# Turning the attention output into channel-major layout: Vector block transposes, SBUF regrouping DMAs and a GpSimd residual add in place of the per-chunk TensorE transposes

A Trainium2 kernel in raw Bass, reviewed for correctness before it was run.

## The reference

~~~python
import numpy as np
import jax
import jax.numpy as jnp
def _softmax(x, axis=-1):
    return jax.nn.softmax(x, axis=axis)
def _gelu(x):
    return jax.nn.gelu(x, approximate=True)
def _silu(x):
    return jax.nn.silu(x)
def _sigmoid(x):
    return jax.nn.sigmoid(x)
def _layernorm(x, axis=-1, eps=1e-5):
    m = jnp.mean(x, axis=axis, keepdims=True)
    v = jnp.var(x, axis=axis, keepdims=True)
    return (x - m) / jnp.sqrt(v + eps)
def _scatter_add(tgt, idx, src, axis=0):
    return tgt.at[idx].add(src)
def _segment_sum(src, seg, n):
    return jax.ops.segment_sum(src, seg, n)
kernel_name = 'mk_conv_preact_d1_conv_nchw256_61aab5'
def setup_inputs(seed: int = 0):
    np.random.seed(seed)
    _w = jnp.asarray
    def _rec_inputs():
        import jax
        import jax.numpy as jnp
        _gk = jax.random.key(seed)
        x = -0.0002928 + 1 * jax.random.normal(jax.random.fold_in(_gk, 1), (4, 256, 64, 64), jnp.float32)
        return x
    x = _rec_inputs()
    def _L0_conv_setup():
        import jax, jax.numpy as jnp
        import numpy as np
        B, C, H, W = (4, 256, 64, 64)
        CQ = C // 4
        key = jax.random.key(seed)
        k1, k2, k3, k4, k5 = jax.random.split(key, 5)
        x = jax.random.normal(k1, (B, C, H, W), dtype=jnp.float32)
        Wq = jax.random.normal(k2, (CQ, C), dtype=jnp.float32) * (1.0 / np.sqrt(C))
        Wk = jax.random.normal(k3, (CQ, C), dtype=jnp.float32) * (1.0 / np.sqrt(C))
        Wv = jax.random.normal(k4, (C, C), dtype=jnp.float32) * (1.0 / np.sqrt(C))
        gamma = jax.random.normal(k5, (1,), dtype=jnp.float32)
        return {'x': x, 'Wq': Wq, 'Wk': Wk, 'Wv': Wv, 'gamma': gamma}
    _L0_conv_all = _L0_conv_setup()
    _L0_conv_in = {k: v for k, v in _L0_conv_all.items() if k in ('Wq', 'Wk', 'Wv', 'gamma', )}
    del _L0_conv_all
    return {
        "x": x,
        "L0_conv_Wq": _L0_conv_in["Wq"],
        "L0_conv_Wk": _L0_conv_in["Wk"],
        "L0_conv_Wv": _L0_conv_in["Wv"],
        "L0_conv_gamma": _L0_conv_in["gamma"],
    }
def reference(x, L0_conv_Wq, L0_conv_Wk, L0_conv_Wv, L0_conv_gamma):
    import jax
    import jax.numpy as jnp
    def _L0_conv_ref(x, Wq, Wk, Wv, gamma):
        import jax, jax.numpy as jnp
        import numpy as np
        B, C, H, W = (4, 256, 64, 64)
        CQ = C // 4
        size = x.shape
        xf = x.reshape(size[0], size[1], -1)
        f = jnp.einsum('qc,bcn->bqn', Wq, xf)
        g = jnp.einsum('qc,bcn->bqn', Wk, xf)
        h = jnp.einsum('vc,bcn->bvn', Wv, xf)
        scores = jnp.einsum('bqn,bqm->bnm', f, g)
        beta = jax.nn.softmax(scores, axis=1)
        o = jnp.einsum('bvn,bnm->bvm', h, beta)
        out = gamma[0] * o + xf
        return out.reshape(size)
    def _gn(v, G=32, eps=1e-5):
        B_, C_, H_, W_ = v.shape
        g = v.reshape(B_, G, C_ // G, H_, W_)
        m = jnp.mean(g, axis=(2, 3, 4), keepdims=True)
        s = jnp.var(g, axis=(2, 3, 4), keepdims=True)
        return ((g - m) / jnp.sqrt(s + eps)).reshape(v.shape)
    def _ln_c(v, eps=1e-6):
        m = jnp.mean(v, axis=1, keepdims=True)
        s = jnp.var(v, axis=1, keepdims=True)
        return (v - m) / jnp.sqrt(s + eps)
    def _ln_t(v, eps=1e-5):
        m = jnp.mean(v, axis=-1, keepdims=True)
        s = jnp.var(v, axis=-1, keepdims=True)
        return (v - m) / jnp.sqrt(s + eps)
    def _to_tokens(v):
        B_, C_, H_, W_ = v.shape
        return v.reshape(B_, C_, H_ * W_).transpose(0, 2, 1)
    def _from_tokens(t, like):
        B_, C_, H_, W_ = like.shape
        return t.transpose(0, 2, 1).reshape(B_, C_, H_, W_)
    x = x + _L0_conv_ref(_gn(x), L0_conv_Wq, L0_conv_Wk, L0_conv_Wv, L0_conv_gamma)
    return x
_drawn_inputs = setup_inputs
def setup_inputs(seed=0):
    import zlib
    import numpy as np
    out = dict(_drawn_inputs(seed))
    spreads = {}
    factors = {}
    for name, (base, spread) in spreads.items():
        noise = np.random.default_rng([zlib.crc32(name.encode()), seed]).standard_normal(out[name].shape)
        drawn = base * np.exp(spread * noise) if base else spread * noise
        out[name] = jnp.asarray(drawn.astype(out[name].dtype))
    for name, factor in factors.items():
        out[name] = (out[name] * factor).astype(out[name].dtype)
    return out
~~~

## The kernel before

This version passed the check below.

~~~python
import concourse.bass as bass
from concourse import mybir
from contextlib import ExitStack
def groupnorm_attention(nc, x, wqT, wkT, wvT, gamma, out):
    f32, f16, i32 = mybir.dt.float32, mybir.dt.float16, mybir.dt.int32
    ALU, ACT, AX = mybir.AluOpType, mybir.ActivationFunctionType, mybir.AxisListType
    BATCH, C, N = x.shape
    P = 128
    H = C // P
    CQ = wqT.shape[1]
    M = 256
    CPB = N // M
    K = BATCH * CPB
    T = N // P
    GT = 4
    G = T // GT
    GW = GT * M
    MB2 = M // P
    RING = 4
    FGW = 512
    NFG = N // FGW
    NPC = 4
    PC = N // NPC
    VW = C + 2 + C
    VL0 = C + 2
    GN = 8
    NG = 32 // GN
    EPS = 1e-5
    SHIFT = 8.0
    RSQRT_GUESS = 0x5F3759DF
    COEF = 22
    COEF_VAR = 10
    SUB_LEAD = 4
    EXP_LEAD = 3
    FG_FIRST = CPB - 3
    V_FIRST = CPB - 1
    STAT_FIRST = 1
    VARS_AT = 5
    ROOTS_AT = 6
    NORM_FIRST = 7
    assert 2 * CQ == P and C == H * P and G == NFG == 8 and MB2 == 2 and CPB == 16
    FG_AT = {(FG_FIRST, 3 + i): i for i in range(5)} | {(FG_FIRST + 1, 3 + i): 5 + i for i in range(3)}
    V_AT = {(V_FIRST, 3 + i): i for i in range(4)}
    V_LATE = {(0, 3 + i): 4 + i for i in range(4)}
    xv = x.rearrange("b (h p) n -> b p h n", p=P)
    ov = out.rearrange("b (h p) n -> b p h n", p=P)
    with ExitStack() as ctx:
        def sb(name, shape, dt):
            return ctx.enter_context(nc.sbuf_tensor(name, shape, dt))
        def sem(name):
            return ctx.enter_context(nc.semaphore(name))
        F1 = sb("F1", [P, N], f16)
        G1 = sb("G1", [P, N], f16)
        GL = sb("GL", [P, N], f16)
        V = sb("V", [P, T * VW], f16)
        XH = sb("XH", [P, H, N], f16)
        XL = sb("XL", [P, H, N], f16)
        wqk = sb("wqk", [P, H, P], f32)
        wv = sb("wv", [P, H, C], f32)
        wqkh = sb("wqkh", [P, H, P], f16)
        wqkl = sb("wqkl", [P, H, P], f16)
        wvh = sb("wvh", [P, H, C], f16)
        wvl = sb("wvl", [P, H, C], f16)
        gam = sb("gam", [P, 1], f32)
        ident = sb("ident", [P, P], f32)
        SC = sb("SC", [P, 2 * T * M], f32)
        x0 = SC[:, T * M:2 * T * M].rearrange("p (h n) -> p h n", h=H)
        PH = sb("PH", [P, RING, GW], f16)
        PL = sb("PL", [P, RING, GW], f16)
        OSB = sb("OSB", [P, MB2, C], f32)
        RES = sb("RES", [P, 2, H, M], f32)
        xin = sb("xin", [P, H, PC], f32)
        xres = sb("xres", [P, H, M], f32)
        MX = sb("MX", [P, 2 * M], f32)
        mxc = sb("mxc", [P, MB2], f32)
        rden = sb("rden", [P, MB2], f32)
        stats = sb("stats", [P, H, NPC * 2, 6], f32)
        mv = sb("mv", [P, H, 2], f32)
        cm = sb("cm", [P, 32], f32)
        cv = sb("cv", [P, 32], f32)
        tm = sb("tm", [P, NG, GN], f32)
        tv = sb("tv", [P, NG, GN], f32)
        gmean = sb("gmean", [P, NG], f32)
        gvar = sb("gvar", [P, NG], f32)
        gr = sb("gr", [P, NG], f32)
        gt = sb("gt", [P, NG], f32)
        bm = sb("bm", [P, NG, GN], f32)
        br = sb("br", [P, NG, GN], f32)
        nmean = sb("nmean", [P, 32], f32)
        nrstd = sb("nrstd", [P, 32], f32)
        rscale = sb("rscale", [P, 2, H], f32)
        rbias = sb("rbias", [P, 2, H], f32)
        O = ctx.enter_context(nc.psum_tensor("O", [P, 2, MB2, 512], f32))
        S = ctx.enter_context(nc.psum_tensor("S", [P, GW], f32))
        XM = ctx.enter_context(nc.psum_tensor("XM", [P, 512], f32))
        MB = ctx.enter_context(nc.psum_tensor("MB", [P, 512], f32))
        w_in = sem("w_in")
        x0_in = [sem(f"x0_in{i}") for i in range(NPC)]
        xin_in = sem("xin_in")
        xres_in = sem("xres_in")
        out_stored = [sem("out_stored0"), sem("out_stored1")]
        consts = sem("consts")
        w_split = sem("w_split")
        w_hi = sem("w_hi")
        xin_read = sem("xin_read")
        x0_measured = sem("x0_measured")
        coef_step = sem("coef_step")
        coefs_ready = sem("coefs_ready")
        res_coefs = sem("res_coefs")
        xn_ready = sem("xn_ready")
        xh_ready = sem("xh_ready")
        xl_ready = [sem("xl_ready0"), sem("xl_ready1")]
        fg_ready = sem("fg_ready")
        fg_hi = sem("fg_hi")
        fg_done = sem("fg_done")
        v_ready = sem("v_ready")
        v_hi = sem("v_hi")
        v_done = sem("v_done")
        s_ready = sem("s_ready")
        s_stored = sem("s_stored")
        s_maxed = sem("s_maxed")
        mx_turned = sem("mx_turned")
        mxc_ready = sem("mxc_ready")
        mb_ready = sem("mb_ready")
        sub_ready = sem("sub_ready")
        exp_done = sem("exp_done")
        pl_ready = sem("pl_ready")
        weighed = sem("weighed")
        rden_ready = sem("rden_ready")
        osb_ready = sem("osb_ready")
        ot_ready = sem("ot_ready")
        res_ready = sem("res_ready")
        out_ready = sem("out_ready")
        block = ctx.enter_context(nc.Block())
        def sc(s):
            k, g = divmod(s, G)
            first = (k % 2) * T * M + g * GW
            return SC[:, first:first + GW]
        def piece(p):
            return slice(p * PC, (p + 1) * PC)
        def late_values(k, g):
            b, j = divmod(k, CPB)
            if (j, g) in V_AT and b + 1 < BATCH:
                return (b + 1) * G + V_AT[j, g]
            if (j, g) in V_LATE and b > 0:
                return b * G + V_LATE[j, g]
            return None
        def next_fg(k, g):
            b, j = divmod(k, CPB)
            if (j, g) in FG_AT and b + 1 < BATCH:
                return (b + 1) * NFG + FG_AT[j, g]
            return None
        @block.sync
        def _(sp):
            for q in range(NPC):
                sp.dma_start(x0[:, :, piece(q)], xv[0, :, :, piece(q)]).then_inc(x0_in[q], 16)
            sp.dma_start(wqk[:, :, 0:CQ], wqT.rearrange("(h p) q -> p h q", p=P)).then_inc(w_in, 16)
            sp.dma_start(wqk[:, :, CQ:P], wkT.rearrange("(h p) q -> p h q", p=P)).then_inc(w_in, 16)
            sp.dma_start(wv[:, :, :], wvT.rearrange("(h p) v -> p h v", p=P)).then_inc(w_in, 16)
            sp.dma_start(gam[:, :], gamma).then_inc(w_in, 16)
            def residual_input(k):
                b, j = divmod(k, CPB)
                sp.dma_start(xres[:, :, :], xv[b, :, :, j * M:(j + 1) * M]).then_inc(xres_in, 16)
            def store(k):
                b, j = divmod(k, CPB)
                sp.wait_ge(out_ready, k + 1)
                sp.dma_start(ov[b, :, :, j * M:(j + 1) * M], RES[:, k % 2, :, :]).then_inc(out_stored[k % 2], 16)
            def load(b, p):
                sp.dma_start(xin[:, :, :], xv[b, :, :, piece(p)]).then_inc(xin_in, 16)
            residual_input(0)
            for k in range(K):
                b, j = divmod(k, CPB)
                if k > 0:
                    store(k - 1)
                if k + 1 < K:
                    sp.wait_ge(res_ready, k + 1)
                    residual_input(k + 1)
                if b + 1 < BATCH:
                    p = j - STAT_FIRST + 1
                    if 0 <= p < NPC:
                        if p > 0:
                            sp.wait_ge(xin_read, b * NPC + p)
                        elif b > 0:
                            sp.wait_ge(xl_ready[1], NPC * (b + 1))
                            sp.wait_ge(xl_ready[0], NPC * (b + 1))
                        load(b + 1, p)
                    p = j - NORM_FIRST + 1
                    if j == STAT_FIRST + NPC - 1:
                        sp.wait_ge(xin_read, (b + 1) * NPC)
                        load(b + 1, 0)
                    elif 0 < p < NPC:
                        sp.wait_ge(xl_ready[1], NPC * (b + 1) + p)
                        load(b + 1, p)
            store(K - 1)
            for parity in range(2):
                sp.wait_ge(out_stored[parity], 16 * K // 2)
        @block.gpsimd
        def _(pool):
            pool.memset(V[:, :].rearrange("p (t w) -> p t w", w=VW)[:, :, C:C + 1], 1.0).then_inc(consts, 1)
            pool.memset(ident[:, :], 0.0).then_inc(consts, 1)
            pool.wait_ge(consts, 2)
            pool.affine_select(out=ident[:, :], in_=ident[:, :], compare_op=ALU.not_equal, fill=1.0,
                               base=0, pattern=[[-1, P]], channel_multiplier=1).then_inc(consts, 1)
            for q in range(NPC):
                pool.wait_ge(xh_ready, 2 * q + 2)
                pool.tensor_tensor(XL[:, 1, piece(q)], x0[:, 1, piece(q)], XH[:, 1, piece(q)],
                                   ALU.subtract).then_inc(xl_ready[1], 1)
            def low_weights(s):
                pool.wait_ge(exp_done, s + 1)
                pool.tensor_tensor(PL[:, s % RING, :], sc(s), PH[:, s % RING, :], ALU.subtract).then_inc(pl_ready, 1)
            def residual(k):
                b = k // CPB
                pool.wait_ge(res_coefs, b + 1)
                pool.wait_ge(xres_in, 16 * (k + 1))
                if k >= 2:
                    pool.wait_ge(out_stored[k % 2], 16 * (k // 2))
                for h in range(H):
                    r = pool.tensor_scalar(RES[:, k % 2, h, :], xres[:, h, :], rscale[:, b % 2, h:h + 1],
                                           rbias[:, b % 2, h:h + 1], ALU.mult, ALU.add)
                r.then_inc(res_ready, 1)
            def low_input(b, p):
                for h in range(H):
                    pool.wait_ge(xh_ready, 2 * (NPC * b + p) + h + 1)
                    pool.tensor_tensor(XL[:, h, piece(p)], xin[:, h, :], XH[:, h, piece(p)],
                                       ALU.subtract).then_inc(xl_ready[h], 1)
            for s in range(EXP_LEAD):
                low_weights(s)
            for n in range(K * G):
                k, g = divmod(n, G)
                b, j = divmod(k, CPB)
                if n + EXP_LEAD < K * G:
                    low_weights(n + EXP_LEAD)
                if g == 4:
                    residual(k)
                if g == 6 and b + 1 < BATCH and NORM_FIRST <= j < NORM_FIRST + NPC:
                    low_input(b + 1, j - NORM_FIRST)
        @block.tensor
        def _(pe):
            mm = nc.tensor.matmul
            def project_fg(u, o):
                b, i = divmod(u, NFG)
                for h in range(H):
                    pe.wait_ge(xl_ready[h], b * NPC + i // 2 + 1)
                n = slice(i * FGW, (i + 1) * FGW)
                for h in range(H):
                    mm(o, wqkh[:, h, :], XH[:, h, n], start=h == 0, stop=False)
                    mm(o, wqkl[:, h, :], XH[:, h, n], start=False, stop=False)
                    m = mm(o, wqkh[:, h, :], XL[:, h, n], start=False, stop=h == H - 1)
                m.then_inc(fg_ready, 1)
            def project_v(u, pair):
                g = u % G
                for i in range(GT):
                    t = g * GT + i
                    o = O[:, pair, i // 2, (i % 2) * C:(i % 2 + 1) * C]
                    for h in range(H):
                        xh, xl = XH[:, h, t * P:(t + 1) * P], XL[:, h, t * P:(t + 1) * P]
                        mm(o, xh, wvh[:, h, :], start=h == 0, stop=False)
                        mm(o, xh, wvl[:, h, :], start=False, stop=False)
                        m = mm(o, xl, wvh[:, h, :], start=False, stop=h == H - 1)
                m.then_inc(v_ready, 1)
            def scores(q):
                k, g = divmod(q, G)
                cols = slice((k % CPB) * M, (k % CPB + 1) * M)
                if q > 0:
                    pe.wait_ge(s_stored, q)
                for i in range(GT):
                    f = F1[:, (g * GT + i) * P:(g * GT + i + 1) * P]
                    mm(S[:, i * M:(i + 1) * M], f, G1[:, cols], start=True, stop=False)
                    m = mm(S[:, i * M:(i + 1) * M], f, GL[:, cols], start=False, stop=True)
                m.then_inc(s_ready, 1)
            def weigh(n):
                k, g = divmod(n, G)
                pe.wait_ge(pl_ready, n + 1)
                for i in range(GT):
                    t = g * GT + i
                    vh = V[:, t * VW:t * VW + C + 1]
                    vl = V[:, t * VW + VL0:t * VW + VL0 + C]
                    for m in range(MB2):
                        o = O[:, k % 2, m, :]
                        cols = slice(i * M + m * P, i * M + (m + 1) * P)
                        mm(o[:, 0:C + 1], PH[:, n % RING, cols], vh, start=t == 0, stop=False)
                        mm(o[:, 0:C], PH[:, n % RING, cols], vl, start=False, stop=False)
                        w = mm(o[:, 0:C + 1], PL[:, n % RING, cols], vh, start=False, stop=t == T - 1)
                w.then_inc(weighed, 1)
            def turn_maxima(c, bank):
                pe.wait_ge(s_maxed, 2 * G * (c + 1))
                for m in range(MB2):
                    for half in range(2):
                        r = nc.tensor.transpose(bank[:, m * M + half * P:m * M + (half + 1) * P],
                                                MX[:, half * M + m * P:half * M + (m + 1) * P], ident[:, :])
                r.then_inc(mx_turned, 1)
            def spread_maxima(c):
                pe.wait_ge(mxc_ready, c + 1)
                if c > 0:
                    pe.wait_ge(sub_ready, c * G)
                for m in range(MB2):
                    r = nc.tensor.transpose(MB[:, m * P:(m + 1) * P], mxc[:, m:m + 1].to_broadcast([P, P]),
                                            ident[:, :])
                r.then_inc(mb_ready, 1)
            def turn_output(k):
                pe.wait_ge(osb_ready, MB2 * (k + 1))
                for h in range(H):
                    for m in range(MB2):
                        r = nc.tensor.transpose(O[:, k % 2, 0, h * M + m * P:h * M + (m + 1) * P],
                                                OSB[:, m, h * P:(h + 1) * P], ident[:, :])
                r.then_inc(ot_ready, 1)
            pe.wait_ge(consts, 3)
            pe.wait_ge(w_split, 2)
            for i in range(NFG + 3):
                if i < NFG:
                    if i >= 4:
                        pe.wait_ge(fg_done, i - 3)
                    project_fg(i, O[:, i // 2 % 2, i % 2, :])
                if i >= 3:
                    pe.wait_ge(fg_done, i - 2)
                    scores(i - 3)
            for g in range(G):
                scores(G + g)
                if g == 1:
                    turn_maxima(0, O[:, 0, 1, :])
                    pe.wait_ge(mxc_ready, 1)
                if g == 3:
                    spread_maxima(0)
                if g >= 2:
                    pe.wait_ge(v_done, g - 1 if g < G - 1 else g)
                project_v(g, (g + 1) % 2 if g < G - 1 else 1)
            for n in range(K * G):
                k, g = divmod(n, G)
                b = k // CPB
                if g == 4 and k + 1 < K:
                    spread_maxima(k + 1)
                if k + 2 < K:
                    nb, i = divmod(k + 2, CPB)
                    if i == 0:
                        pe.wait_ge(fg_done, nb * NFG + g + 1)
                    scores(n + 2 * G)
                if g == 2:
                    if k > 0:
                        turn_output(k - 1)
                    elif k == 0:
                        pe.wait_ge(v_done, G)
                    if k + 1 < K:
                        turn_maxima(k + 1, O[:, (k + 1) % 2, 1, :])
                u = next_fg(k, g)
                if u is not None:
                    pe.wait_ge(out_ready, k)
                    pe.wait_ge(mxc_ready, k + 2)
                    pe.wait_ge(fg_done, u - 1)
                    project_fg(u, O[:, (k + 1) % 2, u % 2, :])
                u = late_values(k, g)
                if u is not None:
                    pe.wait_ge(out_ready, k)
                    pe.wait_ge(mxc_ready, k + 2)
                    pe.wait_ge(v_done, u)
                    project_v(u, (k + 1) % 2)
                if g == 0:
                    if k >= 2:
                        pe.wait_ge(out_ready, k - 1)
                    pe.wait_ge(mxc_ready, k + 1)
                    if k % CPB in (FG_FIRST + 1, FG_FIRST + 2):
                        pe.wait_ge(fg_done, min(b + 1, BATCH - 1) * NFG + (5 if k % CPB == FG_FIRST + 1 else 8))
                if g == 0 and k % CPB == 0:
                    pe.wait_ge(v_done, b * G + len(V_AT) if b else G - 1)
                if g == 0 and k % CPB == 1:
                    pe.wait_ge(v_done, (b + 1) * G)
                if b > 0 and k % CPB == 0 and g >= len(V_AT):
                    pe.wait_ge(v_done, b * G + g + 1)
                weigh(n)
            turn_output(K - 1)
        @block.scalar
        def _(act):
            def store(q):
                act.wait_ge(s_ready, q + 1)
                if q >= 2 * G:
                    act.wait_ge(pl_ready, q - 2 * G + 1)
                nc.scalar.activation(sc(q), S[:, :], ACT.Copy).then_inc(s_stored, 1)
            def exps(s):
                act.wait_ge(sub_ready, s + 1)
                if s >= RING:
                    act.wait_ge(weighed, s - RING + 1)
                nc.scalar.activation(PH[:, s % RING, :], sc(s), ACT.Exp, bias=SHIFT)
                nc.scalar.activation(sc(s), sc(s), ACT.Exp, bias=SHIFT).then_inc(exp_done, 1)
            def round_fg(u, o):
                n = slice(u % NFG * FGW, (u % NFG + 1) * FGW)
                act.wait_ge(fg_ready, u + 1)
                nc.scalar.copy(F1[0:CQ, n], o[0:CQ, :])
                nc.scalar.copy(G1[CQ:P, n], o[CQ:P, :])
                nc.scalar.copy(G1[0:CQ, n], o[CQ:P, :]).then_inc(fg_hi, 1)
            def round_v(u, pair):
                first = u % G * GT * VW
                vh = V[:, first:first + GT * VW].rearrange("p (t w) -> p t w", w=VW)[:, :, 0:C]
                act.wait_ge(v_ready, u + 1)
                nc.scalar.copy(vh, O[:, pair, :, :].rearrange("p m (t c) -> p (m t) c", c=C)).then_inc(v_hi, 1)
            act.wait_ge(w_in, 64)
            nc.scalar.copy(wqkh[:, :, :], wqk[:, :, :])
            nc.scalar.copy(wvh[:, :, :], wv[:, :, :]).then_inc(w_hi, 1)
            for q in range(NPC):
                act.wait_ge(xn_ready, q + 1)
                for h in range(H):
                    nc.scalar.copy(XH[:, h, piece(q)], x0[:, h, piece(q)]).then_inc(xh_ready, 1)
            for i in range(NFG + 3):
                if i < NFG:
                    round_fg(i, O[:, i // 2 % 2, i % 2, :])
                if i >= 3:
                    store(i - 3)
            for g in range(G):
                if g == 0:
                    for h in range(H):
                        act.wait_ge(xl_ready[h], NPC)
                store(G + g)
                round_v(g, (g + 1) % 2 if g < G - 1 else 1)
                if g >= G - EXP_LEAD:
                    exps(g - G + EXP_LEAD)
            for n in range(K * G):
                k, g = divmod(n, G)
                b, j = divmod(k, CPB)
                if k + 2 < K:
                    store(n + 2 * G)
                u = next_fg(k, g)
                if u is not None:
                    round_fg(u, O[:, (k + 1) % 2, u % 2, :])
                u = late_values(k, g)
                if u is not None:
                    round_v(u, (k + 1) % 2)
                if n + EXP_LEAD < K * G:
                    exps(n + EXP_LEAD)
                if g == 6 and b + 1 < BATCH and NORM_FIRST <= j < NORM_FIRST + NPC:
                    p = j - NORM_FIRST
                    act.wait_ge(xn_ready, (b + 1) * NPC + p + 1)
                    for h in range(H):
                        nc.scalar.copy(XH[:, h, piece(p)], xin[:, h, :]).then_inc(xh_ready, 1)
        @block.vector
        def _(dve):
            ve = nc.vector
            def stepper(n, before):
                done = [before]
                def step(ins):
                    done[0] += 1
                    ins.then_inc(coef_step, 1)
                    dve.wait_ge(coef_step, n * COEF + done[0])
                return step, done
            def group_variances(n):
                step, done = stepper(n, 0)
                for h in range(H):
                    last = ve.bn_aggr(mv[:, h, :], stats[:, h, :, :].rearrange("p a b -> p (a b)"))
                step(last)
                ve.tensor_copy(cm[:, 0:H], mv[:, :, 0])
                step(ve.tensor_copy(cv[:, 0:H], mv[:, :, 1]))
                flat = "p a b -> p (a b)"
                ve.transpose(tm[:, :, :].rearrange(flat), cm[:, :])
                step(ve.transpose(tv[:, :, :].rearrange(flat), cv[:, :]))
                step(ve.tensor_reduce(gmean[:, :], tm[:, :, :], axis=AX.X, op=ALU.add))
                step(ve.tensor_scalar(gmean[:, :], gmean[:, :], 1.0 / GN, None, ALU.mult))
                spread = gmean[:, :].unsqueeze(2).to_broadcast([P, NG, GN])
                ve.tensor_copy(bm[:, :, :], spread)
                step(ve.tensor_tensor(tm[:, :, :], tm[:, :, :], spread, ALU.subtract))
                step(ve.tensor_tensor(tm[:, :, :], tm[:, :, :], tm[:, :, :], ALU.mult))
                step(ve.tensor_tensor(tv[:, :, :], tv[:, :, :], tm[:, :, :], ALU.add))
                step(ve.tensor_reduce(gvar[:, :], tv[:, :, :], axis=AX.X, op=ALU.add))
                step(ve.tensor_scalar(gvar[:, :], gvar[:, :], 1.0 / GN, EPS, ALU.mult, ALU.add))
                assert done[0] == COEF_VAR
            def inverse_roots(n):
                step, done = stepper(n, COEF_VAR)
                flat = "p a b -> p (a b)"
                step(ve.tensor_scalar(gt[:, :].bitcast(i32), gvar[:, :].bitcast(i32), 1, None,
                                      ALU.logical_shift_right))
                step(ve.tensor_scalar(gr[:, :].bitcast(i32), gt[:, :].bitcast(i32), -1.0, float(RSQRT_GUESS),
                                      ALU.mult, ALU.add))
                for _ in range(3):
                    step(ve.scalar_tensor_tensor(gt[:, :], gr[:, :], -0.5, gr[:, :], ALU.mult, ALU.mult))
                    step(ve.tensor_tensor(gt[:, :], gt[:, :], gvar[:, :], ALU.mult))
                    step(ve.scalar_tensor_tensor(gr[:, :], gt[:, :], 1.5, gr[:, :], ALU.add, ALU.mult))
                ve.transpose(nmean[:, :], bm[:, :, :].rearrange(flat))
                step(ve.tensor_copy(br[:, :, :], gr[:, :].unsqueeze(2).to_broadcast([P, NG, GN])))
                assert done[0] == COEF
                ve.transpose(nrstd[:, :], br[:, :, :].rearrange(flat)).then_inc(coefs_ready, 1)
                dve.wait_ge(coefs_ready, n + 1)
                ve.tensor_scalar(rscale[:, n % 2, :], nrstd[:, 0:H], 1.0, None, ALU.add)
                ve.scalar_tensor_tensor(rbias[:, n % 2, :], nmean[:, 0:H], -1.0, nrstd[:, 0:H],
                                        ALU.mult, ALU.mult).then_inc(res_coefs, 1)
            def normalise(buf, h):
                return ve.tensor_scalar(buf, buf, nmean[:, h:h + 1], nrstd[:, h:h + 1], ALU.subtract, ALU.mult)
            def maximum(q, half):
                g = q % G
                part = sc(q)[:, half * 2 * M:(half + 1) * 2 * M]
                if half == 0:
                    dve.wait_ge(s_stored, q + 1)
                if q > 0 or half > 0:
                    dve.wait_ge(s_maxed, 2 * q + half)
                if g == 0 and half == 0:
                    ve.tensor_copy(XM[:, :], part).then_inc(s_maxed, 1)
                    return
                if g == G - 1 and half == 1:
                    if q >= 2 * G:
                        dve.wait_ge(mx_turned, q // G)
                    ve.tensor_tensor(MX[:, :], part, XM[:, :], ALU.max).then_inc(s_maxed, 1)
                else:
                    ve.tensor_tensor(XM[:, :], part, XM[:, :], ALU.max).then_inc(s_maxed, 1)
            def column_maxima(c, bank):
                dve.wait_ge(mx_turned, c + 1)
                if c > 0:
                    dve.wait_ge(mb_ready, c)
                ve.tensor_reduce(mxc[:, :], bank.rearrange("p (m n) -> p m n", m=MB2), axis=AX.X,
                                 op=ALU.max).then_inc(mxc_ready, 1)
            def subtract(s):
                k = s // G
                dve.wait_ge(mb_ready, k + 1)
                tile = sc(s).rearrange("p (i m) -> p i m", i=GT)
                ve.tensor_tensor(tile, tile, MB[:, 0:M].unsqueeze(1).to_broadcast([P, GT, M]),
                                 ALU.subtract).then_inc(sub_ready, 1)
            def low_fg(u, o):
                n = slice(u % NFG * FGW, (u % NFG + 1) * FGW)
                dve.wait_ge(fg_hi, u + 1)
                ve.tensor_tensor(F1[CQ:P, n], o[0:CQ, :], F1[0:CQ, n], ALU.subtract)
                ve.tensor_tensor(GL[0:CQ, n], o[CQ:P, :], G1[CQ:P, n], ALU.subtract)
                ve.tensor_tensor(GL[CQ:P, n], o[CQ:P, :], G1[CQ:P, n], ALU.subtract).then_inc(fg_done, 1)
            def low_v(u, pair):
                first = u % G * GT * VW
                group = V[:, first:first + GT * VW].rearrange("p (t w) -> p t w", w=VW)
                dve.wait_ge(v_hi, u + 1)
                ve.tensor_tensor(group[:, :, VL0:VL0 + C], O[:, pair, :, :].rearrange("p m (t c) -> p (m t) c", c=C),
                                 group[:, :, 0:C], ALU.subtract).then_inc(v_done, 1)
            def divide(k):
                dve.wait_ge(weighed, (k + 1) * G)
                ve.reciprocal(rden[:, :], O[:, k % 2, :, C]).then_inc(rden_ready, 1)
            def scale_output(k):
                dve.wait_ge(rden_ready, k + 1)
                if k > 0:
                    dve.wait_ge(ot_ready, k)
                for m in range(MB2):
                    ve.tensor_scalar(OSB[:, m, :], O[:, k % 2, m, 0:C], rden[:, m:m + 1], gam[:, :],
                                     ALU.mult, ALU.mult).then_inc(osb_ready, 1)
            def add_residual(k):
                dve.wait_ge(res_ready, k + 1)
                dve.wait_ge(ot_ready, k + 1)
                ve.tensor_tensor(RES[:, k % 2, :, :], O[:, k % 2, 0, :].rearrange("p (h m) -> p h m", h=H),
                                 RES[:, k % 2, :, :], ALU.add).then_inc(out_ready, 1)
            ve.memset(cm[:, :], 0.0)
            ve.memset(cv[:, :], 1.0)
            for q in range(NPC):
                dve.wait_ge(x0_in[q], 16)
                for a in range(2 * q, 2 * q + 2):
                    for h in range(H):
                        last = ve.bn_stats(stats[:, h, a, :], x0[:, h, a * 512:(a + 1) * 512])
            last.then_inc(x0_measured, 1)
            dve.wait_ge(x0_measured, 1)
            group_variances(0)
            inverse_roots(0)
            for q in range(NPC + 1):
                if q < NPC:
                    for h in range(H):
                        last = normalise(x0[:, h, piece(q)], h)
                    last.then_inc(xn_ready, 1)
                if q > 0:
                    dve.wait_ge(xh_ready, 2 * q)
                    ve.tensor_tensor(XL[:, 0, piece(q - 1)], x0[:, 0, piece(q - 1)], XH[:, 0, piece(q - 1)],
                                     ALU.subtract).then_inc(xl_ready[0], 1)
                if q == 0:
                    dve.wait_ge(w_hi, 1)
                    ve.tensor_tensor(wqkl[:, :, :], wqk[:, :, :], wqkh[:, :, :], ALU.subtract).then_inc(w_split, 1)
                    ve.tensor_tensor(wvl[:, :, :], wv[:, :, :], wvh[:, :, :], ALU.subtract).then_inc(w_split, 1)
            for i in range(NFG + 3):
                if i < NFG:
                    low_fg(i, O[:, i // 2 % 2, i % 2, :])
                if i >= 3:
                    maximum(i - 3, 0)
                    maximum(i - 3, 1)
            for g in range(G):
                if g == 1:
                    column_maxima(0, O[:, 0, 1, :])
                if g < G - 1:
                    maximum(G + g, 0)
                low_v(g, (g + 1) % 2 if g < G - 1 else 1)
                if g < G - 1:
                    maximum(G + g, 1)
                if g >= G - SUB_LEAD:
                    subtract(g - G + SUB_LEAD)
            for n in range(K * G):
                k, g = divmod(n, G)
                b, j = divmod(k, CPB)
                q = n + 2 * G - 1
                if q < K * G:
                    maximum(q, 0)
                if g == 0 and k > 0:
                    divide(k - 1)
                if n + SUB_LEAD < K * G:
                    subtract(n + SUB_LEAD)
                if g == 0 and k > 0:
                    scale_output(k - 1)
                if q < K * G:
                    maximum(q, 1)
                if g == 2:
                    if k + 1 < K:
                        column_maxima(k + 1, O[:, (k + 1) % 2, 1, :])
                    if k > 0:
                        add_residual(k - 1)
                u = next_fg(k, g)
                if u is not None:
                    low_fg(u, O[:, (k + 1) % 2, u % 2, :])
                u = late_values(k, g)
                if u is not None:
                    low_v(u, (k + 1) % 2)
                if g == 5 and b + 1 < BATCH:
                    if STAT_FIRST <= j < STAT_FIRST + NPC:
                        p = j - STAT_FIRST
                        dve.wait_ge(xin_in, 16 * (2 * NPC * b + p + 1))
                        for a in range(2):
                            for h in range(H):
                                last = ve.bn_stats(stats[:, h, 2 * p + a, :], xin[:, h, a * 512:(a + 1) * 512])
                        last.then_inc(xin_read, 1)
                    if j == VARS_AT:
                        dve.wait_ge(xin_read, (b + 1) * NPC)
                        group_variances(b + 1)
                    if j == ROOTS_AT:
                        inverse_roots(b + 1)
                    if NORM_FIRST <= j < NORM_FIRST + NPC:
                        p = j - NORM_FIRST
                        dve.wait_ge(xin_in, 16 * (2 * NPC * b + NPC + p + 1))
                        for h in range(H):
                            last = normalise(xin[:, h, :], h)
                        last.then_inc(xn_ready, 1)
            divide(K - 1)
            scale_output(K - 1)
            add_residual(K - 1)
def kernel(**inputs):
    import numpy as np
    import concourse.bacc as bacc
    from concourse.bass_utils import run_bass_kernel_spmd
    f32 = mybir.dt.float32
    x = np.ascontiguousarray(inputs["x"])
    b, c, hh, ww = x.shape
    arrays = {
        "x": x.reshape(b, c, hh * ww),
        "wqT": np.ascontiguousarray(np.transpose(inputs["L0_conv_Wq"])),
        "wkT": np.ascontiguousarray(np.transpose(inputs["L0_conv_Wk"])),
        "wvT": np.ascontiguousarray(np.transpose(inputs["L0_conv_Wv"])),
        "gamma": np.ascontiguousarray(np.broadcast_to(np.asarray(inputs["L0_conv_gamma"]).reshape(1, 1), (128, 1))),
    }
    nc = bacc.Bacc("TRN2", target_bir_lowering=False, num_devices=1)
    args = [nc.dram_tensor(n, a.shape, f32, kind="ExternalInput").ap() for n, a in arrays.items()]
    out = nc.dram_tensor("out", (b, c, hh * ww), f32, kind="ExternalOutput").ap()
    groupnorm_attention(nc, *args, out)
    r = run_bass_kernel_spmd(nc, [arrays], core_ids=[0])
    return r.results[0]["out"].reshape(b, c, hh, ww)
~~~

## The change

For every chunk but the last, the change takes the output transpose off TensorE and PSUM. Vector transposes `OSB` in independent 32×32 blocks into `OT`. Sixteen SBUF-to-SBUF DMAs on the sync queue move the blocks to their channel partitions in `ATT`, and GpSimd adds `ATT` onto `RES`. A PSUM pair is then free as soon as `scale_output` has read it, so TensorE waits on `osb_ready` instead of `out_ready`; the last chunk keeps the TensorE transpose to shorten the tail.

~~~diff
--- before.py
+++ after.py
@@ -24,8 +24,10 @@
     VW = C + 2 + C
     VL0 = C + 2
     GN = 8
     NG = 32 // GN
+    QP = 32
+    NQ = P // QP
     EPS = 1e-5
     SHIFT = 8.0
     RSQRT_GUESS = 0x5F3759DF
     COEF = 22
@@ -67,8 +69,10 @@
         x0 = SC[:, T * M:2 * T * M].rearrange("p (h n) -> p h n", h=H)
         PH = sb("PH", [P, RING, GW], f16)
         PL = sb("PL", [P, RING, GW], f16)
         OSB = sb("OSB", [P, MB2, C], f32)
+        OT = sb("OT", [P, H, MB2, NQ, QP], f32)
+        ATT = sb("ATT", [P, H, MB2, NQ, QP], f32)
         RES = sb("RES", [P, 2, H, M], f32)
         xin = sb("xin", [P, H, PC], f32)
         xres = sb("xres", [P, H, M], f32)
         MX = sb("MX", [P, 2 * M], f32)
@@ -128,10 +132,13 @@
         weighed = sem("weighed")
         rden_ready = sem("rden_ready")
         osb_ready = sem("osb_ready")
         ot_ready = sem("ot_ready")
+        osb_turned = sem("osb_turned")
+        att_in = [sem(f"att_in{i}") for i in range(NQ)]
         res_ready = sem("res_ready")
         out_ready = sem("out_ready")
+        last_ready = sem("last_ready")
         block = ctx.enter_context(nc.Block())
         def sc(s):
             k, g = divmod(s, G)
             first = (k % 2) * T * M + g * GW
@@ -162,16 +169,28 @@
                 b, j = divmod(k, CPB)
                 sp.dma_start(xres[:, :, :], xv[b, :, :, j * M:(j + 1) * M]).then_inc(xres_in, 16)
             def store(k):
                 b, j = divmod(k, CPB)
-                sp.wait_ge(out_ready, k + 1)
+                if k == K - 1:
+                    sp.wait_ge(last_ready, 1)
+                else:
+                    sp.wait_ge(out_ready, k + 1)
                 sp.dma_start(ov[b, :, :, j * M:(j + 1) * M], RES[:, k % 2, :, :]).then_inc(out_stored[k % 2], 16)
+            def regroup(k):
+                sp.wait_ge(osb_turned, k + 1)
+                if k > 0:
+                    sp.wait_ge(out_ready, k)
+                for q in range(NQ):
+                    for i in range(NQ):
+                        sp.dma_start(ATT[q * QP:(q + 1) * QP, :, :, i, :],
+                                     OT[i * QP:(i + 1) * QP, :, :, q, :]).then_inc(att_in[q], 16)
             def load(b, p):
                 sp.dma_start(xin[:, :, :], xv[b, :, :, piece(p)]).then_inc(xin_in, 16)
             residual_input(0)
             for k in range(K):
                 b, j = divmod(k, CPB)
                 if k > 0:
+                    regroup(k - 1)
                     store(k - 1)
                 if k + 1 < K:
                     sp.wait_ge(res_ready, k + 1)
                     residual_input(k + 1)
@@ -217,8 +236,15 @@
                 for h in range(H):
                     r = pool.tensor_scalar(RES[:, k % 2, h, :], xres[:, h, :], rscale[:, b % 2, h:h + 1],
                                            rbias[:, b % 2, h:h + 1], ALU.mult, ALU.add)
                 r.then_inc(res_ready, 1)
+            def add_attention(k):
+                for q in range(NQ):
+                    pool.wait_ge(att_in[q], 16 * NQ * (k + 1))
+                pool.wait_ge(res_ready, k + 1)
+                flat = "p h m q n -> p (h m q n)"
+                r = RES[:, k % 2, :, :].rearrange("p h n -> p (h n)")
+                pool.tensor_tensor(r, r, ATT[:, :, :, :, :].rearrange(flat), ALU.add).then_inc(out_ready, 1)
             def low_input(b, p):
                 for h in range(H):
                     pool.wait_ge(xh_ready, 2 * (NPC * b + p) + h + 1)
                     pool.tensor_tensor(XL[:, h, piece(p)], xin[:, h, :], XH[:, h, piece(p)],
@@ -231,8 +257,10 @@
                 if n + EXP_LEAD < K * G:
                     low_weights(n + EXP_LEAD)
                 if g == 4:
                     residual(k)
+                if g == 5 and k > 0:
+                    add_attention(k - 1)
                 if g == 6 and b + 1 < BATCH and NORM_FIRST <= j < NORM_FIRST + NPC:
                     low_input(b + 1, j - NORM_FIRST)
         @block.tensor
         def _(pe):
@@ -334,29 +362,27 @@
                     if i == 0:
                         pe.wait_ge(fg_done, nb * NFG + g + 1)
                     scores(n + 2 * G)
                 if g == 2:
-                    if k > 0:
-                        turn_output(k - 1)
-                    elif k == 0:
+                    if k == 0:
                         pe.wait_ge(v_done, G)
                     if k + 1 < K:
                         turn_maxima(k + 1, O[:, (k + 1) % 2, 1, :])
                 u = next_fg(k, g)
                 if u is not None:
-                    pe.wait_ge(out_ready, k)
+                    pe.wait_ge(osb_ready, MB2 * k)
                     pe.wait_ge(mxc_ready, k + 2)
                     pe.wait_ge(fg_done, u - 1)
                     project_fg(u, O[:, (k + 1) % 2, u % 2, :])
                 u = late_values(k, g)
                 if u is not None:
-                    pe.wait_ge(out_ready, k)
+                    pe.wait_ge(osb_ready, MB2 * k)
                     pe.wait_ge(mxc_ready, k + 2)
                     pe.wait_ge(v_done, u)
                     project_v(u, (k + 1) % 2)
                 if g == 0:
                     if k >= 2:
-                        pe.wait_ge(out_ready, k - 1)
+                        pe.wait_ge(osb_ready, MB2 * (k - 1))
                     pe.wait_ge(mxc_ready, k + 1)
                     if k % CPB in (FG_FIRST + 1, FG_FIRST + 2):
                         pe.wait_ge(fg_done, min(b + 1, BATCH - 1) * NFG + (5 if k % CPB == FG_FIRST + 1 else 8))
                 if g == 0 and k % CPB == 0:
@@ -525,17 +551,24 @@
                 ve.reciprocal(rden[:, :], O[:, k % 2, :, C]).then_inc(rden_ready, 1)
             def scale_output(k):
                 dve.wait_ge(rden_ready, k + 1)
                 if k > 0:
-                    dve.wait_ge(ot_ready, k)
+                    dve.wait_ge(osb_turned, k)
                 for m in range(MB2):
                     ve.tensor_scalar(OSB[:, m, :], O[:, k % 2, m, 0:C], rden[:, m:m + 1], gam[:, :],
                                      ALU.mult, ALU.mult).then_inc(osb_ready, 1)
+            def turn_blocks(k):
+                dve.wait_ge(osb_ready, MB2 * (k + 1))
+                if k > 0:
+                    for q in range(NQ):
+                        dve.wait_ge(att_in[q], 16 * NQ * k)
+                ve.transpose(OT[:, :, :, :, :].rearrange("p h m q n -> p h m (q n)"),
+                             OSB[:, :, :].rearrange("p m (h c) -> p h m c", h=H)).then_inc(osb_turned, 1)
             def add_residual(k):
                 dve.wait_ge(res_ready, k + 1)
-                dve.wait_ge(ot_ready, k + 1)
+                dve.wait_ge(ot_ready, 1)
                 ve.tensor_tensor(RES[:, k % 2, :, :], O[:, k % 2, 0, :].rearrange("p (h m) -> p h m", h=H),
-                                 RES[:, k % 2, :, :], ALU.add).then_inc(out_ready, 1)
+                                 RES[:, k % 2, :, :], ALU.add).then_inc(last_ready, 1)
             ve.memset(cm[:, :], 0.0)
             ve.memset(cv[:, :], 1.0)
             for q in range(NPC):
                 dve.wait_ge(x0_in[q], 16)
@@ -588,13 +621,12 @@
                 if g == 0 and k > 0:
                     scale_output(k - 1)
                 if q < K * G:
                     maximum(q, 1)
-                if g == 2:
-                    if k + 1 < K:
-                        column_maxima(k + 1, O[:, (k + 1) % 2, 1, :])
-                    if k > 0:
-                        add_residual(k - 1)
+                if g == 1 and k > 0:
+                    turn_blocks(k - 1)
+                if g == 2 and k + 1 < K:
+                    column_maxima(k + 1, O[:, (k + 1) % 2, 1, :])
                 u = next_fg(k, g)
                 if u is not None:
                     low_fg(u, O[:, (k + 1) % 2, u % 2, :])
                 u = late_values(k, g)
~~~

## The check

The check is the build for the chip, then a run in the instruction-level simulator with its race detector on. The run must end, and the outputs must be finite and agree with the reference within bounds. The ways it can end:

A. it passes
B. a data race: two accesses to the same memory (SBUF, PSUM or DRAM) that nothing orders, a PSUM bank conflict among them
C. a semaphore race: a wait that different increments can meet, or an increment or clear that is not ordered with a wait and can change what the wait sees
D. deadlock or hang: instructions wait on each other for ever, whether the build finds the cycle, the simulator stops, or the run times out
E. NaN or inf turns up in an output or on the way
F. wrong values: finite, but they differ from the reference by more than the check allows
G. a read of memory that was never written or still holds another tile's data, or an access out of bounds
H. the build refuses the kernel: no space, an operand or instruction that the hardware rules do not allow, or a check of the builder such as low-precision accumulation
I. the chip stops the program with an error

## The review, before the run

**PSUM reuse without `turn_output` (highest risk).** At g == 2, `turn_maxima(k + 1, O[:, (k + 1) % 2, 1, :])` writes the bank that `scale_output(k-1)` reads. The explicit `osb_ready` wait in front of it is gone.
- Its remaining wait is `s_maxed >= 2*G*(k+2)`. That last increment is `maximum(q, 1)` with q = (k+2)G−1, so n = kG.
- At n = kG, Vector runs `divide(k - 1)`, `scale_output(k - 1)`, then `maximum(q, 1)`, so both reads precede the increment. The base already relies on a later instruction covering earlier ones (`low_fg`, `xin_read`).
- `weigh(k)` waits `osb_ready >= MB2*(k-1)`, which is chunk k−2 of the same pair.
- `project_fg` and `project_v` wait `MB2*k`, which is chunk k−1, plus `mxc_ready >= k+2` for the maxima in bank 1. All are closed.

**Layout.**
- The block transpose gives OT[32i+a, h, m, q, b] = OSB[32i+b, m, 128h+32q+a].
- The DMA puts that at ATT[32q+a, h, m, i, b], which is channel 128h+32q+a, column 128m+32i+b.
- Flattened, the offset is 256h+128m+32i+b, the same as `RES`. All 16 (q, i) pairs are written, so nothing in `ATT` stays unwritten.

**OSB, OT and ATT hazards.**
- OSB: `turn_blocks` waits `osb_ready >= 2(k+1)`; the next `scale_output` waits `osb_turned`.
- OT: DMAs wait `osb_turned >= k+1`; the next transpose waits all four `att_in >= 64k`.
- ATT: GpSimd waits `64(k+1)`; the next regroup waits `out_ready >= k`.
- Concurrent DMAs write interleaved but disjoint bytes, as the four `x0[:, :, piece(q)]` loads already do.

**Semaphores.**
- `att_in[q]` gets 4×16 = 64 per chunk, 4032 at the end.
- The next 64 cannot start until both waiters have passed: Vector through `osb_turned`, GpSimd through `out_ready`. No wait can be met by a foreign mix. The four-DMA `w_in` is a precedent.
- `out_ready` now counts 0..K−2. `last_ready` and `ot_ready` each reach 1 for chunk K−1, matching their waits.

**RES.** `add_attention` waits `res_ready` before its in-place add. `store(k)` waits `out_ready >= k+1`. `residual(k)` waits `out_stored` for chunk k−2. The tail uses `res_ready` and `ot_ready`.

**Lost indirect orders.** Vector no longer waits on `res_ready` in the loop, yet `inverse_roots` overwrites `rscale`/`rbias`. The chain residual → `add_attention` → `out_ready` → regroup DMA → `att_in` → `turn_blocks` orders this many chunks ahead.

**Deadlock.**
- SP trip k needs Vector g=1 (`osb_turned`), GpSimd g=4 and g=5, Vector g=5 (`xin_read`) and GpSimd g=6 (`xl_ready`), all of trip k.
- GpSimd's g=5 wait needs regroup(k−1), issued at the head of SP trip k. SP trip k−1 depends only on trip k−1 work.
- Vector's `att_in` wait in trip k needs regroup(k−2). No cycle.

**Space.** About 194 KiB per partition before plus 4 KiB for `OT` and `ATT`. The Trainium skill's SBUF page gives about 208 KiB usable.

**Numerics.** The fp32 moves preserve values and the add is the same fp32 add.

**Least trusted place.** `ve.transpose` on `[128, 2, 2, 128]` with a permuted source. Earlier uses are flat `[128, 32]`. The Trainium skill's VectorE page describes independent 32×32 blocks, and each innermost run is 128 = 4×32, so streaming the pattern in order gives the needed result. The remaining doubt is whether the builder accepts three free dimensions. The DMA patterns merge to three dimensions, because the h step 256 is twice the m step 128.

Chances: A 0.80, B 0.04, C 0.02, D 0.03, E 0.01, F 0.03, G 0.01, H 0.05, I 0.01.

Forecast: A.

## The result

The version passed the check. It also gave the right result on a Trainium2 chip.

## An earlier try

An earlier version of this change failed with a semaphore race:

~~~text
SemaphoreRace: DVE (I-31593) increments semaphore 146:out_ready from 63 to 64 and is not ordered after SP (I-1494)'s wait for it >= 63, which can be met by Pool (I-3282) (incremented it to 63) and also by this update: on hardware the wait may pass after either.
~~~

From that version to this one:

~~~diff
--- before.py
+++ after.py
@@ -137,6 +137,7 @@
         att_in = [sem(f"att_in{i}") for i in range(NQ)]
         res_ready = sem("res_ready")
         out_ready = sem("out_ready")
+        last_ready = sem("last_ready")
         block = ctx.enter_context(nc.Block())
         def sc(s):
             k, g = divmod(s, G)
@@ -169,7 +170,10 @@
                 sp.dma_start(xres[:, :, :], xv[b, :, :, j * M:(j + 1) * M]).then_inc(xres_in, 16)
             def store(k):
                 b, j = divmod(k, CPB)
-                sp.wait_ge(out_ready, k + 1)
+                if k == K - 1:
+                    sp.wait_ge(last_ready, 1)
+                else:
+                    sp.wait_ge(out_ready, k + 1)
                 sp.dma_start(ov[b, :, :, j * M:(j + 1) * M], RES[:, k % 2, :, :]).then_inc(out_stored[k % 2], 16)
             def regroup(k):
                 sp.wait_ge(osb_turned, k + 1)
@@ -563,7 +567,7 @@
                 dve.wait_ge(res_ready, k + 1)
                 dve.wait_ge(ot_ready, 1)
                 ve.tensor_tensor(RES[:, k % 2, :, :], O[:, k % 2, 0, :].rearrange("p (h m) -> p h m", h=H),
-                                 RES[:, k % 2, :, :], ALU.add).then_inc(out_ready, 1)
+                                 RES[:, k % 2, :, :], ALU.add).then_inc(last_ready, 1)
             ve.memset(cm[:, :], 0.0)
             ve.memset(cv[:, :], 1.0)
             for q in range(NPC):
~~~

## Which parts matter

Each of these was run through the same check:

- the change without its part at lines 352 to 358 (from `pe.wait_ge(out_ready, k)`) of the kernel before: deadlocked ("DeadlockException: Deadlock detected! / simulate(): machine quiescent with 9 timeline(s) still parked — deadlock: /   core 0 I-1941: parked on SemWait { wait: SyncWait { sync_type: semaphore, id: 134, ant_name: Some("exp_done"), wait_mode: sem_ge_imm, wait_value: Some(127), wait_reg: None }, receive_overhead_ns: 35 }")
- the change without its part at lines 529 to 596 (from `dve.wait_ge(ot_ready, k)`) of the kernel before: deadlocked ("DeadlockException: Deadlock detected! / simulate(): machine quiescent with 42 timeline(s) still parked — deadlock: /   core 0 I-1550: parked on SemWait { wait: SyncWait { sync_type: semaphore, id: 134, ant_name: Some("exp_done"), wait_mode: sem_ge_imm, wait_value: Some(16), wait_reg: None }, receive_overhead_ns: 35 }")

## Why

The change moves work between engines, so every wait on a moved step had to be checked again. The runs bear on three such places; the others rest on reading and on the pass.

**`last_ready` instead of a 64th `out_ready`.** GpSimd adds chunks 0 to 62 and raises `out_ready` to 63. Vector adds chunk 63. In the earlier try Vector raised `out_ready` too, and the tool reported that SP's wait for 63 could be met by either.

That wait is `store(62)`, since `regroup` never waits for more than 62. Vector's final add needs `res_ready` at 64 and `ot_ready` at 1. The GpSimd work behind both ends at n = 508, with `low_weights(511)` and `residual(63)`. `add_attention(62)` comes at n = 509. Vector could therefore have supplied the 63rd count first, and chunk 62 could have been stored without its attention term. A separate semaphore gives each of these waits one producer.

**`osb_ready` in TensorE's waits.** With the part from line 352 left out, the `project_v` and `weigh` waits stay on `out_ready`. The run parked on `exp_done` 127, which only `low_weights(126)` waits for, at GpSimd n = 123 (chunk 15, g = 3).
- TensorE at n = 123 waits `out_ready >= 15` ahead of `project_v(8)`.
- That count is `add_attention(14)`, at GpSimd n = 125, behind the parked `low_weights(126)`.
- `low_weights(126)` needs `exps(126)`, which Scalar reaches at n = 123 only after `round_v(8)`.
- `round_v(8)` waits `v_ready >= 9`, which is that same `project_v(8)`.

The ring is TensorE, GpSimd, Scalar, TensorE. `pe.wait_ge(osb_ready, MB2 * k)` cuts it, because `scale_output` is the last reader of the old output in the PSUM pair; the kept `mxc_ready` wait covers the maxima in bank 1. The run bundles the two waits; 127 points to the `project_v` one. By reading, the `weigh` wait alone closes no ring; not run.

**Vector's waits.** With Vector left as before, `add_residual(0)` at n = 10 waits for `ot_ready` 1, which TensorE now raises only after its loop. Vector had issued `subtract(14)` earlier in the same step; `subtract(15)` belongs to n = 11. `exps(15)` needs that, and `low_weights(15)` waits for `exp_done` 16, the printed number.

**PSUM bank under `turn_maxima`.** Its explicit `osb_ready` wait is gone. It waits `s_maxed >= 2G(k+2)`, met by `maximum((k+2)G − 1, 1)` at Vector n = kG. That call follows `divide(k - 1)` and `scale_output(k - 1)`, so bank 1 has been read. Moving `scale_output` below that `maximum` would remove the order; not run.

**OT, ATT and `att_in`.** `turn_blocks(k)` waits for 64k on all four semaphores before rewriting `OT`. `regroup(k)` waits `out_ready >= k` before rewriting `ATT`. The next four increments on each semaphore thus start only after both waiters have passed the old count. Dropping the `att_in` wait would open an overwrite of `OT`. Dropping the `out_ready` wait in `regroup(k)` alone would not, because `store(k - 1)`, earlier on SP, already waits for the same count. Neither was run.

**Layout.** A 32×32 transpose per block, then a DMA from partition block i, slot q, to partition block q, slot i, gives `RES` order. Swapping i and q on one side would give finite wrong values; not run. The passing comparison confirms the layout and the four-dimensional transpose operand.

The evidence does not show whether the change is faster, nor test the `turn_maxima`, `OT` and `ATT` orders by removing them.

## On a chip

The version also gave the right result on a Trainium2 chip, so the operand forms and the layout hold there; one right run does not exercise every timing and says nothing shown here about speed. The Trainium skill's DMA page says that only the full count on a DMA semaphore means all data has landed. The code keeps to this by waiting for multiples of 64 on `att_in` with no later group in flight.

## The review in hindsight

The forecast of A was right. The deciding step was tracing `turn_maxima`'s remaining wait to `maximum(q, 1)` at n = kG, after `scale_output(k - 1)`. The reuse order of `OT`, `ATT` and `att_in` was also closed by lines, and the doubt about the transpose operand was settled by the pass.

One argument was thinner than the rest: "`out_ready` now counts 0..K−2. `last_ready` and `ot_ready` each reach 1 for chunk K−1, matching their waits." That checks totals only. The totals of the earlier try matched as well, 64 increments against a last wait of 64, yet it had a semaphore race. What removes that race is that `out_ready` now has a single producer, which the review did not say. For `att_in` it did ask whether a foreign increment could meet the wait.

The deadlock section followed SP, GpSimd and Vector. It did not note that TensorE's move to `osb_ready` is needed to avoid a ring through Scalar and GpSimd.

## What to carry to other kernels

When a step moves to another engine, list every wait on its semaphore and ask what that wait really needs; a wait left on the later event can close a ring, as the run that kept `out_ready` ahead of `project_v` showed. When two engines raise one semaphore, matching totals are not enough: check whether the second producer can supply a count that was meant to come from the first. If it can and nothing orders them, giving each producer its own semaphore, as here, removes the race.
